# A change to a kernel

A Trainium2 kernel in Tile. Each change is traced through the code before it is run; then its result is given, and at the end why.

## The inputs

From the reference program:

~~~python
kernel_name = 'mk_recurrent_d1_jaxref_r4_6749d9'
~~~

The reference program's inputs, by name, type and shape:

~~~text
L0_attn_x: float32 [8, 512, 512]
L0_attn_Wq: float32 [512, 512]
L0_attn_bq: float32 [512]
L0_attn_Wk: float32 [512, 512]
L0_attn_bk: float32 [512]
L0_attn_Wv: float32 [512, 512]
L0_attn_bv: float32 [512]
L0_attn_Wo: float32 [512, 512]
L0_attn_bo: float32 [512]
L0_ffn_SU_ug: float32 [512]
L0_ffn_SU_dp: float32 [2048]
L0_ffn_Wscale_ug: float32 [4096]
L0_ffn_Wscale_dp: float32 [512]
L0_ffn_W_up: float32 [2048, 512]
L0_ffn_W_gate: float32 [2048, 512]
L0_ffn_W_down: float32 [512, 2048]
~~~

## The kernel

This version passes the check below.

~~~python
from contextlib import ExitStack
import concourse.bass as bass
import concourse.tile as tile
from concourse import mybir
from concourse.masks import make_identity
from concourse._compat import with_exitstack
F32 = mybir.dt.float32
AF = mybir.ActivationFunctionType
ALU = mybir.AluOpType
PSUM = bass.MemoryType.PSUM
DRAM = bass.MemoryType.DRAM
P1, P2, P7, P3, P4, P5, P6 = range(7)
@with_exitstack
def kernel_body(
    ctx: ExitStack,
    tc: tile.TileContext,
    x: bass.AP,
    wq_t: bass.AP,
    wk_t: bass.AP,
    wv_t: bass.AP,
    wo_t: bass.AP,
    wup_t: bass.AP,
    wgate_t: bass.AP,
    wdown_t: bass.AP,
    cols: bass.AP,
    bo: bass.AP,
    wscale_dp: bass.AP,
    out: bass.AP,
):
    nc = tc.nc
    P = 128
    B, L, D = x.shape
    FF = wup_t.shape[1]
    KD = D // P
    NT = L // P
    NF = FF // P
    NG = NF // 2
    EPS = 1e-5
    QSCALE = 32 ** -0.5
    const = ctx.enter_context(tc.tile_pool(name="const", bufs=1))
    xop = ctx.enter_context(tc.tile_pool(name="xop", bufs=1))
    hop = ctx.enter_context(tc.tile_pool(name="hop", bufs=4))
    wpool = ctx.enter_context(tc.tile_pool(name="wpool", bufs=4))
    xin = ctx.enter_context(tc.tile_pool(name="xin", bufs=1))
    keep = ctx.enter_context(tc.tile_pool(name="keep", bufs=1))
    t4 = ctx.enter_context(tc.tile_pool(name="t4", bufs=8))
    snap = ctx.enter_context(tc.tile_pool(name="snap", bufs=6))
    small = ctx.enter_context(tc.tile_pool(name="small", bufs=2))
    ps = ctx.enter_context(tc.tile_pool(name="ps", bufs=2, space=PSUM))
    dram = ctx.enter_context(tc.tile_pool(name="dram", bufs=1, space=DRAM))
    cols_sb = const.tile([P, cols.shape[1]], F32, tag="cols", name="cols_sb")
    offs = {}
    at = 0
    for name, n in (
        ("bq", KD), ("bk", KD), ("bv", KD), ("su_ug", KD),
        ("su_dp", NF), ("w_up", NF), ("w_gate", NF),
    ):
        offs[name] = at
        at += n
    def col(name, i, n=1):
        return cols_sb[:, offs[name] + i : offs[name] + i + n]
    bo_c = const.tile([P, KD], F32, tag="bo_c", name="bo_c")
    wsc_c = const.tile([P, KD], F32, tag="wsc_c", name="wsc_c")
    ident = const.tile([P, P], F32, tag="ident", name="ident")
    had = const.tile([P, P], F32, tag="had", name="had")
    ones = const.tile([P, 1], F32, tag="ones", name="ones")
    su_ug = const.tile([P, KD], F32, tag="su_ug", name="su_ug")
    su_dp = const.tile([P, NF], F32, tag="su_dp", name="su_dp")
    def load_x(b):
        t = xin.tile([P, NT, D], F32, tag="x", name=f"x_{b}")
        nc.sync.dma_start(t, x[b].rearrange("(n p) d -> p n d", p=P))
        return t
    def layernorm(b, xt):
        mv = small.tile([P, NT, 2], F32, tag="mv", name=f"mv_{b}")
        for t in range(NT):
            st = small.tile([P, 6], F32, tag="st", name=f"st_{b}_{t}")
            nc.vector.bn_stats(st, xt[:, t, :])
            nc.vector.bn_aggr(mv[:, t, :], st)
        rstd = small.tile([P, NT], F32, tag="rstd", name=f"rstd_{b}")
        nc.vector.tensor_scalar(rstd, mv[:, :, 1], EPS, None, ALU.add)
        nc.scalar.activation(rstd, rstd, AF.Sqrt)
        nc.vector.reciprocal(rstd, rstd)
        for t in range(NT):
            nc.vector.tensor_scalar(
                xt[:, t, :], xt[:, t, :], mv[:, t, 0:1], rstd[:, t : t + 1],
                ALU.subtract, ALU.mult,
            )
    def transposed(b, xt, xo):
        s = b % 2
        for t in range(NT):
            pt = ps.tile([P, KD, P], F32, tag="t", name=f"pt_{b}_{t}")
            for c in range(KD):
                nc.tensor.transpose(pt[:, c, :], xt[:, t, c * P : (c + 1) * P], ident)
            nc.scalar.copy(
                xo[:, :, 2 * s : 2 * s + 2, t * P : (t + 1) * P].rearrange("p j h t -> p h j t"),
                pt.rearrange("p (h j) t -> p h j t", h=2),
            )
    def encode_tokens(eng, o):
        eng.tensor_tensor(o[..., P5, :], o[..., P7, :], o[..., P1, :], ALU.subtract)
        eng.tensor_tensor(o[..., P6, :], o[..., P3, :], o[..., P5, :], ALU.subtract)
        eng.tensor_tensor(o[..., P4, :], o[..., P2, :], o[..., P6, :], ALU.subtract)
        eng.tensor_tensor(o[..., P7, :], o[..., P3, :], o[..., P7, :], ALU.subtract)
    def encode_weights(eng, w):
        eng.tensor_tensor(w[:, :, P5, :], w[:, :, P7, :], w[:, :, P4, :], ALU.add)
        eng.tensor_tensor(w[:, :, P6, :], w[:, :, P5, :], w[:, :, P1, :], ALU.subtract)
        eng.tensor_tensor(w[:, :, P3, :], w[:, :, P2, :], w[:, :, P6, :], ALU.subtract)
        eng.tensor_tensor(w[:, :, P7, :], w[:, :, P1, :], w[:, :, P7, :], ALU.subtract)
    kept = {}
    def new_w(name):
        return wpool.tile([P, 2, 7, P], F32, tag="w", name=f"w_{name}")
    def keep_w(name, w):
        d = dram.tile([P, 2 * 7 * P], F32, tag=f"d_{name}", name=f"d_{name}")
        nc.sync.dma_start(d, w.rearrange("p j s e -> p (j s e)"))
        kept[name] = d
        return w
    def stream_w(name):
        w = new_w(name)
        nc.sync.dma_start(w.rearrange("p j s e -> p (j s e)"), kept[name])
        return w
    def raw_w(name, src, r0, dr, c0, dc, eng):
        w = new_w(name)
        for a in range(2):
            for b in range(2):
                place = (P1, P2, P7, P4)[2 * a + b]
                nc.sync.dma_start(
                    w[:, :, place, :],
                    src[r0 + b * dr : r0 + b * dr + 2 * P, c0 + a * dc : c0 + a * dc + P].rearrange(
                        "(j p) e -> p j e", p=P
                    ),
                )
        encode_weights(eng, w)
        return keep_w(name, w)
    tail = []
    def step():
        if tail:
            tail.pop(0)()
    def flush():
        while tail:
            step()
    def group(name, ws, os, dst, then, bias=(None, None), late=False):
        n = len(ws)
        def product(p, i, first, ks=None):
            for k in ks or range(n):
                nc.tensor.matmul(
                    p, ws[k][:, i, :], os[k][:, i, :],
                    start=(first and k == 0), stop=(k == n - 1), skip_group_check=True,
                )
        def snapshot(p, what, b):
            s = snap.tile([P, L], F32, tag="s", name=f"{what}_{name}")
            if b is None:
                nc.scalar.copy(s, p)
            else:
                nc.scalar.activation(s, p, AF.Identity, bias=b)
            return s
        px = ps.tile([P, L], F32, tag="px", name=f"px_{name}")
        py = ps.tile([P, L], F32, tag="py", name=f"py_{name}")
        pz = ps.tile([P, L], F32, tag="pz", name=f"pz_{name}")
        if late:
            product(px, P1, True, range(n - 1))
            step()
            product(py, P2, True, range(n - 1))
            flush()
            product(px, P1, True, range(n - 1, n))
            product(py, P2, True, range(n - 1, n))
        else:
            product(px, P1, True)
            product(py, P2, True)
            step()
        sa = snapshot(px, "sa", bias[0])
        nc.vector.tensor_tensor(dst[0], sa, py, ALU.add)
        product(px, P6, False)
        flush()
        sb = snapshot(px, "sb", bias[1])
        product(pz, P7, True)
        product(px, P5, False)
        sc = snapshot(px, "sc", bias[1])
        nc.vector.tensor_tensor(dst[2], sc, pz, ALU.add)
        def last_x():
            product(px, P3, False)
        def last_z():
            product(pz, P4, False)
            nc.vector.tensor_tensor(dst[1], sb, pz, ALU.add)
            then(px)
        tail.extend((last_x, last_z))
    def attention(p, xo, get_w):
        xs = [xo[:, 0], xo[:, 1]]
        cos = []
        def project(m, g, then):
            w = get_w(m, g)
            lo = t4.tile([P, 2, L], F32, tag="t", name=f"{m}lo_{p}_{g}")
            hi = t4.tile([P, 2, L], F32, tag="t", name=f"{m}hi_{p}_{g}")
            b = (col("b" + m, g), col("b" + m, g + 2))
            def whole(px):
                nc.scalar.activation(lo[:, 1], px, AF.Identity, bias=b[0])
                then((lo, hi))
            group(f"{m}_{p}_{g}", [w[:, 0], w[:, 1]], xs, (lo[:, 0], hi[:, 0], hi[:, 1]), whole, b)
        def elu_plus_one(t, name):
            neg = t4.tile([P, 2, L], F32, tag="t", name=f"neg_{name}")
            nc.vector.tensor_scalar(neg, t, 0.0, None, ALU.min)
            nc.scalar.activation(neg, neg, AF.Exp)
            nc.vector.scalar_tensor_tensor(t, t, 0.0, neg, ALU.max, ALU.add)
        def heads(g):
            co = hop.tile([P, 7, L], F32, tag="h", name=f"co_{p}_{g}")
            cos.append(co)
            phi = {}
            def with_k(ks):
                phi["k"] = ks
                for h in range(2):
                    elu_plus_one(ks[h], f"k_{p}_{g}_{h}")
            def with_v(vs):
                ks = phi["k"]
                for h in range(2):
                    nc.gpsimd.tensor_tensor(vs[h], vs[h], ks[h], ALU.mult)
                    for s in range(2):
                        nc.vector.tensor_tensor_scan(
                            ks[h][:, s], ones.to_broadcast([P, L]), vs[h][:, s], 0.0, ALU.mult, ALU.add
                        )
            def with_q(qs):
                ks = phi["k"]
                for h in range(2):
                    elu_plus_one(qs[h], f"q_{p}_{g}_{h}")
                    nc.vector.scalar_tensor_tensor(
                        co[:, h : h + 3 : 2, :], ks[h], QSCALE, qs[h], ALU.mult, ALU.mult
                    )
                encode_tokens(nc.gpsimd, co)
            project("k", g, with_k)
            project("v", g, with_v)
            project("q", g, with_q)
        for g in range(2):
            heads(g)
        return cos
    def project_out(p, co, get_w, s_sb):
        def out_tiles(g):
            w = get_w("o", g)
            b = (bo_c[:, g : g + 1], bo_c[:, g + 2 : g + 3])
            group(
                f"o_{p}_{g}", [w[:, 0], w[:, 1]], co,
                (s_sb[:, g, 0], s_sb[:, g + 2, 0], s_sb[:, g + 2, 1]),
                lambda px: nc.scalar.activation(s_sb[:, g, 1], px, AF.Identity, bias=b[0]), b,
            )
        for g in range(2):
            out_tiles(g)
    def hidden(p, f, xo, get_w):
        xs = [xo[:, 0], xo[:, 1]]
        w = get_w("gate", f)
        lo = t4.tile([P, 2, L], F32, tag="t", name=f"glo_{p}_{f}")
        hi = t4.tile([P, 2, L], F32, tag="t", name=f"ghi_{p}_{f}")
        def with_gate(px):
            nc.scalar.activation(lo[:, 0], lo[:, 0], AF.Silu, scale=col("w_gate", f))
            nc.scalar.activation(lo[:, 1], px, AF.Silu, scale=col("w_gate", f))
            nc.scalar.activation(hi, hi, AF.Silu, scale=col("w_gate", f + NG))
        group(f"gate_{p}_{f}", [w[:, 0], w[:, 1]], xs, (lo[:, 0], hi[:, 0], hi[:, 1]), with_gate)
        w = get_w("up", f)
        ulo = t4.tile([P, 1, L], F32, tag="u", bufs=2, name=f"ulo_{p}_{f}")
        uhi = t4.tile([P, 2, L], F32, tag="t", name=f"uhi_{p}_{f}")
        ho = hop.tile([P, 7, L], F32, tag="h", name=f"ho_{p}_{f}")
        def with_up(px):
            nc.gpsimd.tensor_tensor(ho[:, P1], lo[:, 0], ulo[:, 0], ALU.mult)
            nc.vector.tensor_tensor(ho[:, P7], lo[:, 1], px, ALU.mult)
            nc.gpsimd.tensor_tensor(ho[:, P2 : P3 + 1 : 2], hi, uhi, ALU.mult)
            encode_tokens(nc.gpsimd, ho)
        group(f"up_{p}_{f}", [w[:, 0], w[:, 1]], xs, (ulo[:, 0], uhi[:, 0], uhi[:, 1]), with_up)
        return ho
    def down(p, half, hos, get_w, d_sb):
        def out_tiles(g):
            ws = [get_w("down", (g, 2 * half + k)) for k in range(2)]
            wl = [ws[k // 2][:, k % 2] for k in range(4)]
            if half == 0:
                dst = (d_sb[:, g, 0], d_sb[:, g + 2, 0], d_sb[:, g + 2, 1])
                def then(px):
                    nc.scalar.copy(d_sb[:, g, 1], px)
            else:
                lo = t4.tile([P, 1, L], F32, tag="u", bufs=2, name=f"dlo_{p}_{g}")
                hi = t4.tile([P, 2, L], F32, tag="t", name=f"dhi_{p}_{g}")
                dst = (lo[:, 0], hi[:, 0], hi[:, 1])
                def then(px):
                    nc.vector.tensor_tensor(d_sb[:, g, 1], d_sb[:, g, 1], px, ALU.add)
                    nc.gpsimd.tensor_tensor(d_sb[:, g, 0], d_sb[:, g, 0], lo[:, 0], ALU.add)
                    nc.gpsimd.tensor_tensor(d_sb[:, g + 2], d_sb[:, g + 2], hi, ALU.add)
            group(f"dn_{p}_{half}_{g}", wl, hos, dst, then, late=(g == 0))
        for g in range(2):
            out_tiles(g)
    def finish(p, s_sb, d_sb):
        for o in (0, 2, 1, 3):
            nc.scalar.activation(d_sb[:, o], d_sb[:, o], AF.Silu, scale=wsc_c[:, o : o + 1])
            nc.gpsimd.tensor_tensor(s_sb[:, o], s_sb[:, o], d_sb[:, o], ALU.mult)
        for s in range(2):
            b = 2 * p + s
            for t in range(NT):
                y = small.tile([P, D], F32, tag="y", name=f"y_{b}_{t}")
                nc.sync.dma_start(y, x[b, t * P : (t + 1) * P, :])
                pt = ps.tile([P, KD, P], F32, tag="t", name=f"po_{b}_{t}")
                for o in range(KD):
                    nc.tensor.transpose(pt[:, o, :], s_sb[:, o, s, t * P : (t + 1) * P], ident)
                nc.vector.tensor_tensor(y, y, pt.rearrange("p o t -> p (o t)"), ALU.add)
                nc.sync.dma_start(out[b, t * P : (t + 1) * P, :], y)
    def butterfly(eng, dst, src, h):
        s = src.rearrange("p (a t h) e -> p a t (h e)", t=2, h=h)
        d = dst.rearrange("p (a t h) e -> p a t (h e)", t=2, h=h)
        eng.tensor_tensor(d[:, :, 0], s[:, :, 0], s[:, :, 1], ALU.add)
        eng.tensor_tensor(d[:, :, 1], s[:, :, 0], s[:, :, 1], ALU.subtract)
    def folded_w(name, src, f):
        r = t4.tile([P, KD, 2 * P], F32, tag="t", name=f"r_{name}_{f}")
        r2 = t4.tile([P, KD, 2 * P], F32, tag="t", name=f"r2_{name}_{f}")
        for a in range(2):
            c0 = (a * NG + f) * P
            nc.sync.dma_start(
                r[:, :, a * P : (a + 1) * P], src[:, c0 : c0 + P].rearrange("(c p) e -> p c e", p=P)
            )
        butterfly(nc.vector, r2, r, 2)
        butterfly(nc.vector, r, r2, 1)
        w = new_w(f"{name}_{f}")
        for b in range(2):
            p = ps.tile([P, 2, 2, P], F32, tag="t", name=f"pw_{name}_{f}_{b}")
            nc.tensor.matmul(
                p.rearrange("p j a e -> p (j a e)"), had,
                r[:, 2 * b : 2 * b + 2].rearrange("p c e -> p (c e)"), start=True, stop=True,
            )
            for j in range(2):
                place = (slice(P1, P7 + 1, 2), slice(P2, P4 + 1, 3))[b]
                nc.scalar.activation(
                    w[:, j, place, :], p[:, j], AF.Copy, scale=su_ug[:, 2 * b + j : 2 * b + j + 1]
                )
        encode_weights(nc.vector, w)
        return keep_w(f"{name}_{f}", w)
    wd_f = dram.tile([FF, D], F32, tag="wd_f", name="wd_f")
    def butterflies_down(o):
        rr = keep.tile([P, 2, NF, P], F32, tag="d", name=f"rd_{o}")
        r, r2 = rr[:, 0], rr[:, 1]
        nc.sync.dma_start(r, wdown_t[:, o * P : (o + 1) * P].rearrange("(c p) e -> p c e", p=P))
        butterfly(nc.gpsimd, r2, r, 8)
        butterfly(nc.gpsimd, r, r2, 4)
        butterfly(nc.gpsimd, r2, r, 2)
        butterfly(nc.gpsimd, r, r2, 1)
        return r
    def fold_down(o, r):
        for a in range(NF // 4):
            p = ps.tile([P, 4, P], F32, tag="t", name=f"pwd_{o}_{a}")
            nc.tensor.matmul(
                p.rearrange("p c e -> p (c e)"), had,
                r[:, 4 * a : 4 * a + 4].rearrange("p c e -> p (c e)"), start=True, stop=True,
            )
            nc.vector.tensor_tensor(
                r[:, 4 * a : 4 * a + 4], p,
                su_dp[:, 4 * a : 4 * a + 4].unsqueeze(2).to_broadcast([P, 4, P]), ALU.mult,
            )
        nc.sync.dma_start(wd_f[:, o * P : (o + 1) * P].rearrange("(c p) e -> p c e", p=P), r)
    sources = {"q": wq_t, "k": wk_t, "v": wv_t, "o": wo_t}
    def first_w(m, g):
        if m == "gate":
            return folded_w(m, wgate_t, g)
        if m == "up":
            return folded_w(m, wup_t, g)
        if m == "down":
            og, jp = g
            return raw_w(f"down_{og}_{jp}", wd_f, jp * 2 * P, FF // 2, og * P, 2 * P, nc.gpsimd)
        return raw_w(f"{m}_{g}", sources[m], 0, 2 * P, g * P, 2 * P, nc.gpsimd)
    def later_w(m, g):
        return stream_w(f"down_{g[0]}_{g[1]}" if m == "down" else f"{m}_{g}")
    order = [(m, g) for g in range(2) for m in ("k", "v", "q")]
    for f in range(NG):
        order += [("gate", f), ("up", f)]
        if f == 0:
            order += [("o", 0), ("o", 1)]
        if f % (NG // 2) == NG // 2 - 1:
            order += [("down", (g, 2 * (2 * f // NG) + k)) for g in range(2) for k in range(2)]
    queue = [(p, *key) for p in range(B // 2) for key in order]
    ahead = []
    def ask(n):
        while queue and len(ahead) < n:
            p, m, g = queue.pop(0)
            ahead.append(((m, g), (first_w if p == 0 else later_w)(m, g)))
    def get_w(m, g):
        ask(1)
        key, w = ahead.pop(0)
        assert key == (m, g), (key, m, g)
        ask(2)
        return w
    xs = [load_x(0), load_x(1)]
    nc.sync.dma_start(cols_sb, cols)
    nc.sync.dma_start(bo_c, bo.rearrange("(c p) -> p c", p=P))
    nc.sync.dma_start(wsc_c, wscale_dp.rearrange("(c p) -> p c", p=P))
    make_identity(nc, ident)
    nc.vector.memset(ones, 1.0)
    had2 = const.tile([P, P], F32, tag="had2", name="had2")
    src = ident
    for i in range(7):
        dst = had if i % 2 == 0 else had2
        s = src.rearrange("p (a t h) -> p a t h", t=2, h=1 << i)
        d = dst.rearrange("p (a t h) -> p a t h", t=2, h=1 << i)
        nc.vector.tensor_tensor(d[:, :, 0, :], s[:, :, 0, :], s[:, :, 1, :], ALU.add)
        nc.vector.tensor_tensor(d[:, :, 1, :], s[:, :, 0, :], s[:, :, 1, :], ALU.subtract)
        src = dst
    nc.vector.tensor_scalar(su_ug, col("su_ug", 0, KD), D ** -0.5, None, ALU.mult)
    nc.vector.tensor_tensor(su_dp, col("su_dp", 0, NF), col("w_up", 0, NF), ALU.mult)
    nc.vector.tensor_scalar(wsc_c, wsc_c, FF ** -0.5, None, ALU.mult)
    xo = xop.tile([P, 2, 7, L], F32, tag="xo", name="xo_0")
    for b in range(2):
        layernorm(b, xs[b])
        transposed(b, xs[b], xo)
    for p in range(B // 2):
        encode_tokens(nc.vector, xo)
        co = attention(p, xo, get_w)
        s_sb = keep.tile([P, KD, 2, L], F32, tag="s", name=f"s_{p}")
        more = p + 1 < B // 2
        for half in range(2):
            hos = []
            for k in range(NG // 2):
                hos.append(hidden(p, half * (NG // 2) + k, xo, get_w))
                if half == 0 and k == 0:
                    project_out(p, co, get_w, s_sb)
                if p == 0 and half == 0 and k < 2:
                    for o in (2 * k, 2 * k + 1):
                        fold_down(o, butterflies_down(o))
                if more and half == 1 and k == 0:
                    xs = [load_x(2 * p + 2), load_x(2 * p + 3)]
                if more and half == 1 and k == 1:
                    for s in range(2):
                        layernorm(2 * p + 2 + s, xs[s])
            if more and half == 1:
                xo = xop.tile([P, 2, 7, L], F32, tag="xo", name=f"xo_{p + 1}")
                for s in range(2):
                    transposed(2 * p + 2 + s, xs[s], xo)
            if half == 0:
                d_sb = keep.tile([P, KD, 2, L], F32, tag="d", name=f"d_{p}")
            down(p, half, hos, get_w, d_sb)
        flush()
        finish(p, s_sb, d_sb)
_OUT = (8, 512, 512)
def kernel(**inputs):
    import numpy as np
    import concourse.bacc as bacc
    from concourse.bass_utils import run_bass_kernel_spmd
    a = {k[3:]: np.asarray(v) for k, v in inputs.items()}
    def columns(v):
        return v.reshape(-1, 128).T
    laid = {
        "x": a["attn_x"],
        "wq_t": a["attn_Wq"].T,
        "wk_t": a["attn_Wk"].T,
        "wv_t": a["attn_Wv"].T,
        "wo_t": a["attn_Wo"].T,
        "wup_t": a["ffn_W_up"].T,
        "wgate_t": a["ffn_W_gate"].T,
        "wdown_t": a["ffn_W_down"].T,
        "cols": np.concatenate(
            [
                columns(a[n])
                for n in (
                    "attn_bq", "attn_bk", "attn_bv", "ffn_SU_ug", "ffn_SU_dp", "ffn_Wscale_ug",
                )
            ],
            axis=1,
        ),
        "bo": a["attn_bo"],
        "wscale_dp": a["ffn_Wscale_dp"],
    }
    nc = bacc.Bacc("TRN2", target_bir_lowering=False, num_devices=1)
    arrays, args = {}, []
    for name, v in laid.items():
        v = np.ascontiguousarray(v)
        arrays[f"in_{name}_dram"] = v
        args.append(
            nc.dram_tensor(f"in_{name}_dram", v.shape, mybir.dt.from_np(v.dtype), kind="ExternalInput").ap()
        )
    args.append(nc.dram_tensor("out_0_dram", _OUT, F32, kind="ExternalOutput").ap())
    with tile.TileContext(nc) as tc:
        kernel_body(tc, *args)
    r = run_bass_kernel_spmd(nc, [arrays], core_ids=[0])
    return r.results[0]["out_0_dram"]
~~~

## The check

Each version is built for the chip and then run in the instruction-level simulator with its race detector on. The run must end, and the outputs must be finite and agree with the reference within bounds. A version can fail by a data race, a semaphore race, a deadlock, NaN or inf, wrong values, a read of memory that it has not written, or a refusal by the build. The simulator fills memory that was never written with NaN and refuses most reads of bytes that still belong to an earlier tile. Tile gives a tile its slot at its first write; tiles of one tag take their slots in the order in which the code first writes them, while other ready work may be reordered; a deadlock over slots is found when the kernel is built. The race detector takes semaphore waits and drains, with what follows from them, as order. Queue order serves between TensorE's matmuls and transposes, except in the row-tile case below; on another engine it does not order a compute instruction's write after an earlier compute instruction's read, whatever the distance. It also counts as data races, when nothing orders them, two engines on one PSUM bank and 32-partition quadrant, reads included; two matmuls from different row tiles of one tiling mode into one bank and quadrant; and two Pool instructions in which different Q7 cores both read or both write the same 16 partitions, the cores being counted from each operand's start partition. A wait on an engine's compute instruction covers its earlier compute instructions. Most reads of SBUF or PSUM bytes last written under another tensor's name are refused, padding included.

## Change 1, to the kernel above

~~~diff
--- before.py
+++ after.py
@@ -66,8 +66,9 @@
     ones = const.tile([P, 1], F32, tag="ones", name="ones")
     su_ug = const.tile([P, KD], F32, tag="su_ug", name="su_ug")
     su_dp = const.tile([P, NF], F32, tag="su_dp", name="su_dp")
-    def load_x(b):
-        t = xin.tile([P, NT, D], F32, tag="x", name=f"x_{b}")
+    def load_x(b, t=None):
+        if t is None:
+            t = xin.tile([P, NT, D], F32, tag="x", name=f"x_{b}")
         nc.sync.dma_start(t, x[b].rearrange("(n p) d -> p n d", p=P))
         return t
     def layernorm(b, xt):
@@ -91,10 +92,20 @@
             pt = ps.tile([P, KD, P], F32, tag="t", name=f"pt_{b}_{t}")
             for c in range(KD):
                 nc.tensor.transpose(pt[:, c, :], xt[:, t, c * P : (c + 1) * P], ident)
-            nc.scalar.copy(
-                xo[:, :, 2 * s : 2 * s + 2, t * P : (t + 1) * P].rearrange("p j h t -> p h j t"),
-                pt.rearrange("p (h j) t -> p h j t", h=2),
-            )
+            o = xo[:, :, :, t * P : (t + 1) * P]
+            if s == 0:
+                nc.scalar.copy(
+                    o[:, :, P1 : P2 + 1].rearrange("p j h t -> p h j t"),
+                    pt.rearrange("p (h j) t -> p h j t", h=2),
+                )
+            else:
+                b12, b22 = pt[:, 0:2], pt[:, 2:4]
+                nc.scalar.copy(o[:, :, P3], b22)
+                nc.vector.tensor_tensor(o[:, :, P5], b12, o[:, :, P1], ALU.subtract)
+                nc.vector.tensor_tensor(o[:, :, P6], b22, o[:, :, P5], ALU.subtract)
+                nc.vector.tensor_tensor(o[:, :, P7], o[:, :, P3], b12, ALU.subtract)
+        if s == 1:
+            nc.gpsimd.tensor_tensor(xo[:, :, P4], xo[:, :, P2], xo[:, :, P6], ALU.subtract)
     def encode_tokens(eng, o):
         eng.tensor_tensor(o[..., P5, :], o[..., P7, :], o[..., P1, :], ALU.subtract)
         eng.tensor_tensor(o[..., P6, :], o[..., P3, :], o[..., P5, :], ALU.subtract)
@@ -137,7 +148,7 @@
     def flush():
         while tail:
             step()
-    def group(name, ws, os, dst, then, bias=(None, None), late=False):
+    def group(name, ws, os, dst, then, bias=(None, None), late=False, at_x=None, add=False, done=None):
         n = len(ws)
         def product(p, i, first, ks=None):
             for k in ks or range(n):
@@ -145,13 +156,20 @@
                     p, ws[k][:, i, :], os[k][:, i, :],
                     start=(first and k == 0), stop=(k == n - 1), skip_group_check=True,
                 )
-        def snapshot(p, what, b):
+        def snapshot(p, what, i):
             s = snap.tile([P, L], F32, tag="s", name=f"{what}_{name}")
-            if b is None:
+            b = bias[min(i, 1)]
+            if add:
+                nc.vector.tensor_tensor(s, p, dst[i], ALU.add)
+            elif b is None:
                 nc.scalar.copy(s, p)
             else:
                 nc.scalar.activation(s, p, AF.Identity, bias=b)
             return s
+        def output(i, s, p):
+            nc.vector.tensor_tensor(dst[i], s, p, ALU.add)
+            if done:
+                done(i)
         px = ps.tile([P, L], F32, tag="px", name=f"px_{name}")
         py = ps.tile([P, L], F32, tag="py", name=f"py_{name}")
         pz = ps.tile([P, L], F32, tag="pz", name=f"pz_{name}")
@@ -166,23 +184,26 @@
             product(px, P1, True)
             product(py, P2, True)
             step()
-        sa = snapshot(px, "sa", bias[0])
-        nc.vector.tensor_tensor(dst[0], sa, py, ALU.add)
+        sa = snapshot(px, "sa", 0)
+        output(0, sa, py)
         product(px, P6, False)
         flush()
-        sb = snapshot(px, "sb", bias[1])
+        sb = snapshot(px, "sb", 1)
         product(pz, P7, True)
         product(px, P5, False)
-        sc = snapshot(px, "sc", bias[1])
-        nc.vector.tensor_tensor(dst[2], sc, pz, ALU.add)
+        sc = snapshot(px, "sc", 2)
+        output(2, sc, pz)
         def last_x():
             product(px, P3, False)
+            if at_x:
+                at_x(px)
         def last_z():
             product(pz, P4, False)
-            nc.vector.tensor_tensor(dst[1], sb, pz, ALU.add)
-            then(px)
+            output(1, sb, pz)
+            if then:
+                then(px)
         tail.extend((last_x, last_z))
-    def attention(p, xo, get_w):
+    def attention(p, xo, get_w, between):
         xs = [xo[:, 0], xo[:, 1]]
         cos = []
         def project(m, g, then):
@@ -228,6 +249,7 @@
             project("q", g, with_q)
         for g in range(2):
             heads(g)
+            between(g)
         return cos
     def project_out(p, co, get_w, s_sb):
         def out_tiles(g):
@@ -261,39 +283,46 @@
             encode_tokens(nc.gpsimd, ho)
         group(f"up_{p}_{f}", [w[:, 0], w[:, 1]], xs, (ulo[:, 0], uhi[:, 0], uhi[:, 1]), with_up)
         return ho
-    def down(p, half, hos, get_w, d_sb):
+    def down(p, half, hos, get_w, s_sb, d_sb):
         def out_tiles(g):
             ws = [get_w("down", (g, 2 * half + k)) for k in range(2)]
             wl = [ws[k // 2][:, k % 2] for k in range(4)]
-            if half == 0:
-                dst = (d_sb[:, g, 0], d_sb[:, g + 2, 0], d_sb[:, g + 2, 1])
-                def then(px):
+            places = ((g, 0), (g + 2, 0), (g + 2, 1))
+            eng = (nc.gpsimd, nc.vector)[g]
+            def gated(o, s):
+                nc.scalar.activation(d_sb[:, o, s], d_sb[:, o, s], AF.Silu, scale=wsc_c[:, o : o + 1])
+                eng.tensor_tensor(s_sb[:, o, s], s_sb[:, o, s], d_sb[:, o, s], ALU.mult)
+            def at_x(px):
+                if half == 0:
                     nc.scalar.copy(d_sb[:, g, 1], px)
-            else:
-                lo = t4.tile([P, 1, L], F32, tag="u", bufs=2, name=f"dlo_{p}_{g}")
-                hi = t4.tile([P, 2, L], F32, tag="t", name=f"dhi_{p}_{g}")
-                dst = (lo[:, 0], hi[:, 0], hi[:, 1])
-                def then(px):
+                else:
                     nc.vector.tensor_tensor(d_sb[:, g, 1], d_sb[:, g, 1], px, ALU.add)
-                    nc.gpsimd.tensor_tensor(d_sb[:, g, 0], d_sb[:, g, 0], lo[:, 0], ALU.add)
-                    nc.gpsimd.tensor_tensor(d_sb[:, g + 2], d_sb[:, g + 2], hi, ALU.add)
-            group(f"dn_{p}_{half}_{g}", wl, hos, dst, then, late=(g == 0))
+                    gated(g, 1)
+            group(
+                f"dn_{p}_{half}_{g}", wl, hos, [d_sb[:, o, s] for o, s in places], None,
+                late=(g == 0), at_x=at_x, add=(half == 1), done=(lambda i: gated(*places[i])) if half else None,
+            )
         for g in range(2):
             out_tiles(g)
-    def finish(p, s_sb, d_sb):
-        for o in (0, 2, 1, 3):
-            nc.scalar.activation(d_sb[:, o], d_sb[:, o], AF.Silu, scale=wsc_c[:, o : o + 1])
-            nc.gpsimd.tensor_tensor(s_sb[:, o], s_sb[:, o], d_sb[:, o], ALU.mult)
-        for s in range(2):
-            b = 2 * p + s
+    def load_y(p):
+        ys = {}
+        for s in (1, 0):
+            for h in range(NT // 2):
+                y = t4.tile([P, 2, D], F32, tag="t", name=f"y_{p}_{s}_{h}")
+                nc.sync.dma_start(
+                    y, x[2 * p + s, 2 * h * P : 2 * (h + 1) * P, :].rearrange("(n p) d -> p n d", p=P)
+                )
+                ys[s, h] = y
+        return ys
+    def finish(p, s_sb, ys):
+        for s in (1, 0):
             for t in range(NT):
-                y = small.tile([P, D], F32, tag="y", name=f"y_{b}_{t}")
-                nc.sync.dma_start(y, x[b, t * P : (t + 1) * P, :])
-                pt = ps.tile([P, KD, P], F32, tag="t", name=f"po_{b}_{t}")
+                y = ys[s, t // 2][:, t % 2]
+                pt = ps.tile([P, KD, P], F32, tag="t", name=f"po_{p}_{s}_{t}")
                 for o in range(KD):
                     nc.tensor.transpose(pt[:, o, :], s_sb[:, o, s, t * P : (t + 1) * P], ident)
                 nc.vector.tensor_tensor(y, y, pt.rearrange("p o t -> p (o t)"), ALU.add)
-                nc.sync.dma_start(out[b, t * P : (t + 1) * P, :], y)
+                nc.sync.dma_start(out[2 * p + s, t * P : (t + 1) * P, :], y)
     def butterfly(eng, dst, src, h):
         s = src.rearrange("p (a t h) e -> p a t (h e)", t=2, h=h)
         d = dst.rearrange("p (a t h) e -> p a t (h e)", t=2, h=h)
@@ -325,9 +354,9 @@
         return keep_w(f"{name}_{f}", w)
     wd_f = dram.tile([FF, D], F32, tag="wd_f", name="wd_f")
     def butterflies_down(o):
-        rr = keep.tile([P, 2, NF, P], F32, tag="d", name=f"rd_{o}")
+        rr = keep.tile([P, 2, NF, P], F32, tag="ds"[o % 2], name=f"rd_{o}")
         r, r2 = rr[:, 0], rr[:, 1]
-        nc.sync.dma_start(r, wdown_t[:, o * P : (o + 1) * P].rearrange("(c p) e -> p c e", p=P))
+        nc.scalar.dma_start(r, wdown_t[:, o * P : (o + 1) * P].rearrange("(c p) e -> p c e", p=P))
         butterfly(nc.gpsimd, r2, r, 8)
         butterfly(nc.gpsimd, r, r2, 4)
         butterfly(nc.gpsimd, r2, r, 2)
@@ -376,11 +405,15 @@
         assert key == (m, g), (key, m, g)
         ask(2)
         return w
-    xs = [load_x(0), load_x(1)]
-    nc.sync.dma_start(cols_sb, cols)
-    nc.sync.dma_start(bo_c, bo.rearrange("(c p) -> p c", p=P))
-    nc.sync.dma_start(wsc_c, wscale_dp.rearrange("(c p) -> p c", p=P))
+    xs = [load_x(b, hop.tile([P, 7, D], F32, tag="h", name=f"x_{b}")[:, :NT]) for b in range(2)]
+    nc.scalar.dma_start(cols_sb, cols)
+    nc.scalar.dma_start(bo_c, bo.rearrange("(c p) -> p c", p=P))
+    nc.scalar.dma_start(wsc_c, wscale_dp.rearrange("(c p) -> p c", p=P))
     make_identity(nc, ident)
+    xo = xop.tile([P, 2, 7, L], F32, tag="xo", name="xo_0")
+    for b in range(2):
+        layernorm(b, xs[b])
+        transposed(b, xs[b], xo)
     nc.vector.memset(ones, 1.0)
     had2 = const.tile([P, P], F32, tag="had2", name="had2")
     src = ident
@@ -394,13 +427,20 @@
     nc.vector.tensor_scalar(su_ug, col("su_ug", 0, KD), D ** -0.5, None, ALU.mult)
     nc.vector.tensor_tensor(su_dp, col("su_dp", 0, NF), col("w_up", 0, NF), ALU.mult)
     nc.vector.tensor_scalar(wsc_c, wsc_c, FF ** -0.5, None, ALU.mult)
-    xo = xop.tile([P, 2, 7, L], F32, tag="xo", name="xo_0")
-    for b in range(2):
-        layernorm(b, xs[b])
-        transposed(b, xs[b], xo)
+    rd = {}
+    def between(p, g):
+        if p == 0:
+            for o in (2 * g, 2 * g + 1):
+                fold_down(o, rd[o])
+            if g == 0:
+                for o in (2, 3):
+                    rd[o] = butterflies_down(o)
     for p in range(B // 2):
-        encode_tokens(nc.vector, xo)
-        co = attention(p, xo, get_w)
+        if p == 0:
+            ask(2)
+            for o in (0, 1):
+                rd[o] = butterflies_down(o)
+        co = attention(p, xo, get_w, lambda g: between(p, g))
         s_sb = keep.tile([P, KD, 2, L], F32, tag="s", name=f"s_{p}")
         more = p + 1 < B // 2
         for half in range(2):
@@ -409,9 +449,6 @@
                 hos.append(hidden(p, half * (NG // 2) + k, xo, get_w))
                 if half == 0 and k == 0:
                     project_out(p, co, get_w, s_sb)
-                if p == 0 and half == 0 and k < 2:
-                    for o in (2 * k, 2 * k + 1):
-                        fold_down(o, butterflies_down(o))
                 if more and half == 1 and k == 0:
                     xs = [load_x(2 * p + 2), load_x(2 * p + 3)]
                 if more and half == 1 and k == 1:
@@ -423,9 +460,11 @@
                     transposed(2 * p + 2 + s, xs[s], xo)
             if half == 0:
                 d_sb = keep.tile([P, KD, 2, L], F32, tag="d", name=f"d_{p}")
-            down(p, half, hos, get_w, d_sb)
+            else:
+                ys = load_y(p)
+            down(p, half, hos, get_w, s_sb, d_sb)
         flush()
-        finish(p, s_sb, d_sb)
+        finish(p, s_sb, ys)
 _OUT = (8, 512, 512)
 def kernel(**inputs):
     import numpy as np
~~~

### Trace

**Step 1, the hunks.**
- `load_x(b, t=None)`: accepts a ready destination.
- `transposed`: folds the token encoding in. It touches PSUM tag "t" and `xo` places 0..6; Vector and GpSimd gain work.
- `group`/`snapshot`/`output`: new `at_x`, `add`, `done`; `snapshot` takes an index.
- `attention`: calls `between(g)` after each head group.
- `down`: accumulates in `d_sb` directly and gates `s_sb` through `gated`; the t4 tiles `dlo`, `dhi` go.
- `load_y`/`finish`: four `y` tiles of t4 tag "t" replace `small` tag "y".
- `butterflies_down`: tags "d" and "s" alternate; its load moves to the ACT queue.
- Setup: `x_0`, `x_1` come from hop tag "h"; layernorm and transposes move ahead of `had`.
- Main loop: early `ask(2)`, `rd`, and `ys = load_y(p)` before the second `down`.

**Step 2, sizes.** `wl` has four entries, matched by `hos` of length NG//2, so NG=8, NF=16, FF=2048; KD=NT=4, L=D=512. A hop tile is 7·512·4 = 14336 B, the same for `x_b`. A t4 "t" tile is 4096 B, and `y` [P,2,512] is 4096 B. `rd` is 2·16·128·4 = 16384 B, equal to `s_sb` and `d_sb`. The `small` "y" tag disappears, so space shrinks.

**Step 3, does the new encoding give the old values?** The places are P1=0, P2=1, P7=2, P3=3, P4=4, P5=5, P6=6. The old copy put s=1, h=0 in place 2 (raw b12) and h=1 in place 3 (b22). Then P5=b12−P1, P6=P3−P5, P4=P2−P6, P7=P3−b12. The new lines write P3=b22, P5=b12−P1, P6=b22−P5, P7=P3−b12, and P4=P2−P6 after the t loop. `pt` is laid out (h j), so `pt[:, 0:2]` is h=0 for both j and `pt[:, 2:4]` is h=1. Each operand of the P3, P5, P6 and P7 lines is [P,2,128]. P1 and P2 come from the call with s=0, which always precedes. The removed `encode_tokens(nc.vector, xo)` is covered for later pairs, because `b = 2p+2+s` has the same parity. Values agree.

**Step 4, is each operand legal?** Vector's P5, P6 and P7 each have one PSUM input and one SBUF input; the Trainium skill's PSUM page allows at most one. P4 on GpSimd reads SBUF only. `snapshot` with `add` reads `px` and SBUF `dst[i]`; `output` reads SBUF `s` and one PSUM tile. All outputs are fp32 in SBUF and all start at partition 0, so no operands start in different quadrants.

**Step 5, do ScalarE and VectorE collide on `pt`?** `nc.scalar.copy(o[:, :, P3], b22)` and the P5 subtraction read one bank at disjoint columns, and read against read collides too. They touch the same tile `pt`, and Tile serializes any two engines on one bank of a tensor. Closed there. The P7 line also needs ScalarE's P3, a tracked dependence.

**Step 6, hop slots.** First writes on tag "h" go x_0, x_1, co_0_0, co_0_1, ho_0, ho_1, ho_2, ho_3, with 4 slots. ho_0 and ho_1 need x_0 and x_1 released, and their last reads are the transposes in setup. ho_2 and ho_3 need the `co` tiles, last read by `project_out`; its tail drains in the gate_0_1 group. ho_4 needs ho_0, whose last read is the tail of dn_0_0_1, drained inside gate_0_4 before `with_up` of f=4. Only `[:, :NT]` of x_b is written or read, so the three spare rows stay untouched. No cycle.

**Step 7, can the `y` tiles starve tag "t"?** Each hidden takes glo, ghi, uhi. The eight tiles before `y` are two of f=5, three of f=6 and three of f=7. The four `y` tiles replace two of f=5 and glo, ghi of f=6. The f=6 pair is last read by `with_up(6)`, run in gate_p_7's flush, before `load_y` in the code. uhi_7's first write, `output(2, ...)`, also precedes it. Between `load_y` and `finish` nothing allocates from "t": `dhi` is gone, and asks made in that stretch are raw or streamed weights. `finish(p)` comes before the next pair's `klo`. Not a deadlock.

**Step 8, xin and xo.** `load_x(3)` shares one slot with x_2 and waits for `transposed(2)`. That needs xo_1, which needs the last reads of xo_0 in up_0_7's tail. The tail runs in the late `down` group, later in the code. Could Vector's new operations, or GpSimd's P4, block that tail? They are not ready until the slot frees, and other ready work may be scheduled ahead. The tail's own inputs include xo_0, the up_7 weights, `lo`, `hi`, `ulo` and `uhi`, none of which waits on xo_1. PSUM tag "t" has two slots held by pt_2_0 and pt_2_1; the tail uses px and pz. Hence the chain ends.

**Step 9, rd tiles.** Tag "d": rd_0, rd_2, d_0. Tag "s": rd_1, rd_3, s_0. rd_0 and rd_1 are built before attention and folded in `between(0, 0)`; rd_2 and rd_3 are written next and folded in `between(0, 1)`. s_0 is first written in `project_out` and d_0 in `down`, both after. `wd_f` has all four column blocks before any "down" key is asked. `su_dp` and `had` precede the loop. The ACT-queue load of rd_2 waits for rd_0's store, whose fold comes earlier and does not wait for that load.

**Step 10, the down arithmetic by hand.** For g=0, half 1: `sa = px + d[0,0]`, then `d[0,0] = sa + py`, then gate. Next `sb = px + d[2,0]` and `sc = px + d[2,1]`, then `d[2,1] = sc + pz`. In `last_x`, px receives P3 and `at_x` adds it to d[0,1]. Finally `d[2,0] = sb + pz`. px is complete after P3 and unchanged by `last_z`, so moving the read forward keeps its value. g=1 handles 1 and 3. Each quarter of `d_sb` is written in half 0, read once more and gated exactly once. `bias[min(i, 1)]` reproduces 0, 1, 1. The lambda's `places` and `gated` belong to their own `out_tiles` call, so delayed tails see the right g.

**Step 11, does `finish` read completed data?** `flush()` runs the last `at_x` and `output(1, ...)` first. `s_sb` is complete before gating, since project_out's tail drained long before. `ys[s, t // 2][:, t % 2]` for t=3 is rows 384..511, matching `out`. Sum, store and slot reuse are tracked by Tile.

**Step 12, early setup.** `ident` is made before the transposes. `ones`, `had` and `cols_sb` products are used only later. The early `ask(2)` takes k and v of g=0, and `get_w` pops the same keys, so its assert holds.

**Step 13, weighing.** No fault appears. The riskiest access is xo_1's encoding, blocked on a slot freed later in the code; the late group's `flush()` together with allowed reordering closes it. Next is the shared `pt` bank, closed by Tile's bank serialization. The forecast is a pass.

Verdict before the run: it passes the check (chance of passing: 85 in 100).

### Result

The version passed the check.

## Why change 1 passed

A near version read memory that it had not written, or went out of bounds:

~~~text
RuntimeError: Attempt to read data for sbuf tensor khi_0_0_285 (id: 37) accessed memory that's partially uninitialized
~~~

From that version to this one:

~~~diff
--- before.py
+++ after.py
@@ -149,5 +149,5 @@
         while tail:
             step()
-    def group(name, ws, os, dst, then, bias=(None, None), late=False, add=False, done=None):
+    def group(name, ws, os, dst, then, bias=(None, None), late=False, at_x=None, add=False, done=None):
         n = len(ws)
         def product(p, i, first, ks=None):
@@ -196,8 +196,11 @@
         def last_x():
             product(px, P3, False)
-            then(px)
+            if at_x:
+                at_x(px)
         def last_z():
             product(pz, P4, False)
             output(1, sb, pz)
+            if then:
+                then(px)
         tail.extend((last_x, last_z))
     def attention(p, xo, get_w, between):
@@ -290,5 +293,5 @@
                 nc.scalar.activation(d_sb[:, o, s], d_sb[:, o, s], AF.Silu, scale=wsc_c[:, o : o + 1])
                 eng.tensor_tensor(s_sb[:, o, s], s_sb[:, o, s], d_sb[:, o, s], ALU.mult)
-            def then(px):
+            def at_x(px):
                 if half == 0:
                     nc.scalar.copy(d_sb[:, g, 1], px)
@@ -297,6 +300,6 @@
                     gated(g, 1)
             group(
-                f"dn_{p}_{half}_{g}", wl, hos, [d_sb[:, o, s] for o, s in places], then,
-                late=(g == 0), add=(half == 1), done=(lambda i: gated(*places[i])) if half else None,
+                f"dn_{p}_{half}_{g}", wl, hos, [d_sb[:, o, s] for o, s in places], None,
+                late=(g == 0), at_x=at_x, add=(half == 1), done=(lambda i: gated(*places[i])) if half else None,
             )
         for g in range(2):
~~~

The fragile place is the moment when `group` calls its consumer. In the passing version `last_x` runs only `product(px, P3, False)` and `at_x`, while `then(px)` stands in `last_z`, after `output(1, sb, pz)`, which writes `dst[1]`.

For the K projection `dst` is `(lo[:, 0], hi[:, 0], hi[:, 1])`. So `hi[:, 0]` gets its first write there. `then` is `whole`, which runs `with_k`, and its `elu_plus_one(ks[h], ...)` reads all of `hi` at h=1.

The near version called `then(px)` in `last_x`, one tail entry earlier. `hi[:, 1]` was already written by `output(2, sc, pz)`, `hi[:, 0]` was not. The message fits: it names `khi_0_0`, the first K group's `hi`, as partially uninitialized. It does not name the reader; likely it is the `min` in `elu_plus_one`.

The code decides this: Tile orders a read after writes that precede it in program order, so a write issued later cannot supply it. `at_x` may stay early because it reads `px`, complete after P3, and, of `d_sb` and `s_sb`, only the `(g, 1)` slice, which is not in `places`. The base kernel was protected the same way: its `then(px)` followed the `dst[1]` write in `last_z`.

On a chip. No chip run of this version is shown, and a pass in the simulator leaves that open.

The trace in hindsight. Step 10 comes nearest: it shows that the early `px` read in `down` is sound. No step closes the real risk, that the consumers which read `dst[1]`, those of `attention` and `hidden`, must still run after `output(1, sb, pz)`; step 7 only uses the position of `with_up`.

Step 7 is false for p=0: "two of f=5, three of f=6 and three of f=7". `get_w("up", 6)` asks up_7 ahead, and `folded_w` takes `r` and `r2` from the same tag. The eight are glo, ghi of f=6, `r`, `r2` of up_7, uhi of f=6, and three of f=7. The `y` tiles then replace glo, ghi of f=6 and that `r`, `r2`. The count holds for later p, and no deadlock follows.

The pass settles the slot and ordering doubts of steps 6 to 9 for the simulator and build only.

To carry over. When a callback is split or moved between deferred stages, list for each caller every slice it reads and check that the slice's first write is issued before the call, not only that the PSUM argument is complete.
